# A change to a kernel

A Trainium2 kernel in raw Bass. Each change is traced through the code before it is run; then its result is given, and at the end why.

## The inputs

The reference program's inputs, by name, type and shape:

~~~text
x: float32 [1, 1024, 128]
cond_1024: float32 [1, 128]
ctx_1024: float32 [1, 6404, 128]
L0_xcond_q_mu: float32 [1, 1, 128]
L0_xcond_q_logsig: float32 [1, 1, 128]
L0_xcond_lnkv_g: float32 [128]
L0_xcond_lnkv_b: float32 [128]
L0_xcond_lnq_g: float32 [128]
L0_xcond_lnq_b: float32 [128]
L0_xcond_lnm_g: float32 [128]
L0_xcond_lnm_b: float32 [128]
L0_xcond_lnp_g: float32 [128]
L0_xcond_lnp_b: float32 [128]
L0_xcond_wk: float32 [128, 128]
L0_xcond_bk: float32 [128]
L0_xcond_wv: float32 [128, 128]
L0_xcond_bv: float32 [128]
L0_xcond_wq: float32 [128, 128]
L0_xcond_bq: float32 [128]
L0_xcond_wu: float32 [128, 128]
L0_xcond_bu: float32 [128]
L0_xcond_w1: float32 [128, 128]
L0_xcond_b1: float32 [128]
L0_xcond_w2: float32 [128, 128]
L0_xcond_b2: float32 [128]
L0_ffn_ln1_w: float32 [128]
L0_ffn_ln1_b: float32 [128]
L0_ffn_q_w: float32 [128, 128]
L0_ffn_q_b: float32 [128]
L0_ffn_k_w: float32 [128, 128]
L0_ffn_k_b: float32 [128]
L0_ffn_v_w: float32 [128, 128]
L0_ffn_v_b: float32 [128]
L0_ffn_o_w: float32 [128, 128]
L0_ffn_o_b: float32 [128]
L0_ffn_ln2_w: float32 [128]
L0_ffn_ln2_b: float32 [128]
L0_ffn_router_w: float32 [128, 16]
L0_ffn_fc1_w: float32 [16, 128, 512]
L0_ffn_fc1_b: float32 [16, 512]
L0_ffn_fc2_w: float32 [16, 512, 128]
L0_ffn_fc2_b: float32 [16, 128]
L1_xcond_ln1_w: float32 [128]
L1_xcond_ln1_b: float32 [128]
L1_xcond_ln2_w: float32 [128]
L1_xcond_ln2_b: float32 [128]
L1_xcond_Wq: float32 [1024, 128]
L1_xcond_Wkv: float32 [2048, 128]
L1_xcond_Wo: float32 [128, 1024]
L1_ffn_rW1: float32 [128, 256]
L1_ffn_rb1: float32 [256]
L1_ffn_rW2: float32 [256, 4]
L1_ffn_rb2: float32 [4]
L1_ffn_We1: float32 [4, 128, 512]
L1_ffn_be1: float32 [4, 512]
L1_ffn_We2: float32 [4, 512, 128]
L1_ffn_be2: float32 [4, 128]
~~~

## The kernel

This version passes the check below. Parts that the changes do not touch are left out, as marked.

~~~python
import concourse.bass as bass
from concourse import mybir
from contextlib import ExitStack
F32 = mybir.dt.float32
F32R = mybir.dt.float32r
BF16 = mybir.dt.bfloat16
U32 = mybir.dt.uint32
ALU = mybir.AluOpType
ACT = mybir.ActivationFunctionType
AX = mybir.AxisListType.X
ds = bass.ds
P = 128
D = 128
TOKENS = 1024
TT = TOKENS // P
CTX = 6404
# ... lines 17 to 26 left out
GROUP = 4
# ... lines 28 to 53 left out
class Signal:
    def __init__(self, sem):
        self.sem, self.total = sem, 0
    def at(self, n):
        return self.total + n
    def link(self, engine, instruction):
        self.total += 1
        instruction.then_inc(self.sem, 1)
        engine.wait_ge(self.sem, self.total)
# ... lines 63 to 118 left out
def norms_and_clears(k, once, twice, turned, queries_by_row, keys_by_row, values, zeros, mask, peaks):
    S = {name: k.sig("norms_" + name) for name in ("scaled", "rooted", "cleared", "normed", "turned", "kept", "hidden")}
    step = k.sig("norm_step")
    mean, variance, root = k.moments[:, 0:TT, 0], k.moments[:, 0:TT, 1], k.stat
    with k.nc.Block() as block:
        @block.vector
        def _(v):
# ... lines 126 to 131 left out
            v.tensor_scalar(root[:, 0, 0:TT], variance, 1.0 + EPS, EPS * EPS, ALU.mult, ALU.add).then_inc(S["scaled"].sem, 1)
            v.tensor_scalar(root[:, 1, 0:TT], variance, EPS, None, ALU.add).then_inc(S["scaled"].sem, 1)
# ... lines 134 to 161 left out
        def _(pool):
            pool.wait_ge(S["scaled"].sem, S["scaled"].at(1))
            pool.tensor_tensor(k.stat[:, 2, 0:TT], root[:, 0, 0:TT], k.half[:, 0:TT], ALU.pow).then_inc(S["rooted"].sem, 1)
            pool.memset(values[:], 0.0).then_inc(S["cleared"].sem, 1)
            pool.wait_ge(S["scaled"].sem, S["scaled"].at(2))
# ... lines 167 to 172 left out
def transpose_rows(k, src, dst, gain=None, shift=None):
    turned, kept = k.sig("turned"), k.sig("turned_kept")
    with k.nc.Block() as block:
# ... lines 176 to 188 left out
        def _(act):
            act.wait_ge(turned.sem, turned.at(TT))
            if gain is None:
                act.activation(dst[:, 512:1024], k.ps[:, 1, :], ACT.Copy).then_inc(kept.sem, 1)
# ... lines 193 to 214 left out
RING = 3
def slot_attention(k, A):
# ... lines 217 to 219 left out
    S = {name: k.sig("slot_" + name) for name in (
        "constants", "columns", "rows", "squares", "x", "varied", "rooted", "shifted", "normed", "turned", "kept", "keys", "high",
        "low", "scaled", "biases", "bias_kept", "transposed", "arranged", "combined", "combined_kept", "sigma", "x_varied",
        "x_rooted", "x_normed", "spread", "made", "q_varied", "q_rooted", "q_normed", "q_turned", "q_kept", "q_made", "q_high",
        "q_low", "scored", "largest", "bias", "expd", "copied", "inverted", "subbed", "weighed", "weighed_high",
        "valued", "added", "cleared", "counted", "summed", "vsum", "biased", "rows_biased", "updated", "rows_made", "m_varied", "m_rooted",
# ... lines 226 to 234 left out
    def wait(engine, name, n):
        if n > 0:
            engine.wait_ge(S[name].sem, n)
# ... lines 238 to 241 left out
    with ExitStack() as ctx:
        sb = lambda name, shape, dtype=F32: k.sb(name, shape, dtype, ctx=ctx)
        k_high = sb("k_high", [P, CTX], F32R)
        k_low = sb("k_low", [P, CTX], F32R)
# ... lines 246 to 250 left out
        update = sb("slots_update", [P, TOKENS])
        q_high = sb("q_high", [P, TOKENS], F32R)
        q_low = sb("q_low", [P, TOKENS], F32R)
        probs = sb("slot_probs", [P, RING, TOKENS])
# ... lines 255 to 282 left out
        with nc.Block() as block:
# ... lines 284 to 306 left out
            def _(pe):
# ... lines 308 to 314 left out
                def project(n):
                    wait(pe, "kept", n + 1)
                    wait(pe, "low", n - 1)
# ... lines 318 to 331 left out
                def transpose_values():
                    wait(pe, "scaled", 2)
# ... lines 334 to 346 left out
                def score(it, i):
# ... lines 348 to 352 left out
                    if it == 0 and i % PREP == 0:
                        wait(pe, "low", i // PREP + 1)
# ... lines 355 to 375 left out
                for n in range(PIECES):
# ... lines 377 to 384 left out
                    if n == 1:
                        wait(pe, "scaled", 1)
# ... lines 387 to 392 left out
                for h in range(2):
                    wait(pe, "low", PIECES)
# ... lines 395 to 429 left out
            def _(act):
# ... lines 431 to 454 left out
                def exponential(it, i):
# ... lines 456 to 461 left out
                    wait(act, "added", g - RING + 1)
# ... lines 463 to 479 left out
                for it in range(ITERATIONS):
# ... lines 481 to 484 left out
                    wait(act, "added", (it + 1) * N)
# ... lines 486 to 498 left out
            def _(v):
# ... lines 500 to 519 left out
                    done("low", v.scalar_tensor_tensor(out=k_low[:, at], in0=key_banks[n % 2][:, 0:width_of(n)], scalar=bias[:],
                                                       in1=k_high[:, at].bitcast(F32), op0=ALU.add, op1=ALU.subtract))
# ... lines 522 to 546 left out
                def bound(it, i):
# ... lines 548 to 550 left out
                    wait(v, "largest", g + 1)
                    done("bias", v.tensor_scalar(small[0:n, r, 1:2], small[0:n, r, 0:1], -SLOT_SCALE, None, ALU.mult))
                def subtract(it, i):
                    g, n, r = it * N + i, rows_of_tile(i), i % RING
                    wait(v, "copied", g + 1)
                    wait(v, "added", g - RING + 1)
# ... lines 557 to 562 left out
                        done("scaled", v.tensor_scalar(to[:], k.square(name), k.col("L0_xcond_lnkv_g"), None, ALU.mult))
# ... lines 564 to 608 left out
                for it in range(ITERATIONS):
# ... lines 610 to 616 left out
                    if it == 0:
                        wait(v, "summed", 1)
# ... lines 619 to 652 left out
            def _(pool):
# ... lines 654 to 659 left out
                def weigh(it, i):
                    g, n, r = it * N + i, rows_of_tile(i), i % RING
                    wait(pool, "inverted", g + 1)
                    wait(pool, "added", g - RING + 1)
# ... lines 664 to 721 left out
def causal_parts(k, xaT, spare, context, queries_by_row, keys_by_row, values, zeros, mask, peaks, sent):
    nc = k.nc
    S = {name: k.sig("parts_" + name) for name in ("laid", "projected", "whole", "high", "low", "zeroed")}
    scale = 0
    with nc.Block() as block:
# ... lines 727 to 752 left out
        def _(v):
            v.wait_ge(S["laid"].sem, S["laid"].at(3))
            for n, half in enumerate(halves):
# ... lines 756 to 760 left out
                v.tensor_tensor(values[:, half, :, 0:HD0], by_head(k.ps[:, half, 2 * D:3 * D]),
                                by_head(k.row("L0_ffn_v_b").unsqueeze(1).to_broadcast([P, 4, D])),
                                ALU.add).then_inc(S["low"].sem, 1)
                for m, (whole, rows, high, low) in enumerate(((context, queries_by_row, HIGH, MIXED),
                                                              (spare, keys_by_row, HIGH, OTHER))):
                    v.wait_ge(S["high"].sem, S["high"].at(2 * n + m + 1))
                    v.tensor_tensor(rows[:, half, :, low:low + HD0], by_head(whole[:, half, :]),
                                    rows[:, half, :, high:high + HD0].bitcast(F32),
                                    ALU.subtract).then_inc(S["low"].sem, 1)
            v.wait_ge(S["low"].sem, S["low"].at(6))
        @block.scalar
        def _(act):
            act.wait_ge(S["laid"].sem, S["laid"].at(3))
            for n, half in enumerate(halves):
                for m, (whole, rows, other) in enumerate(((context, queries_by_row, OTHER),
# ... lines 776 to 779 left out
                    act.activation(flat(rows[:, half, :, other:other + HD0]), source,
                                   ACT.Copy).then_inc(S["high"].sem, 1)
# ... lines 782 to 788 left out
    order = [("queries", 0), ("keys", 0)] + [("fill", 0) + f for f in fills] + [("shift", 0)]
# ... lines 790 to 810 left out
def causal_attention(k, hidden, xaT, spare, context, sent):
    nc = k.nc
    with ExitStack() as ctx:
# ... lines 814 to 819 left out
        probs = k.sb("causal_probs", [P, 3, GROUP, TOKENS], ctx=ctx)
# ... lines 821 to 825 left out
        peak = k.sb("causal_peaks", [P, TT, GROUP], ctx=ctx)
        norms_and_clears(k, hidden, spare, xaT, queries_by_row, keys_by_row, values, zeros, mask, peaks)
        causal_parts(k, xaT, spare, context, queries_by_row, keys_by_row, values, zeros, mask, peaks, sent)
        S = {name: k.sig("causal_" + name, True) for name in (
            "made", "taken_vector", "taken_scalar", "piece", "peaked", "negated", "selected", "added", "kept",
            "inverted")}
        ring = [k.ps[:, 2 * n:2 * n + 2, :] for n in range(SLOTS)]
        out = k.ps[:, 6:8, :]
        order = causal_order()
# ... lines 835 to 847 left out
        def wait(engine, name, n):
            if n > 0:
                engine.wait_ge(S[name].sem, S[name].at(n))
        def slot(unit):
            return ring[place[unit] % SLOTS]
        def wait_taken(engine, unit):
            wait(engine, *taken[unit])
        def wait_made(engine, unit):
            wait(engine, "made", place[unit] + 1)
        with nc.Block() as block:
            @block.tensor
            def _(pe):
# ... lines 860 to 869 left out
                def score(unit, g, j, a, b, pair):
                    for n in range(2):
                        h = slice(PART * (2 * pair + n), PART * (2 * pair + n) + USED)
                        last = pe.matmul(slot(unit)[:, n, 0:b - a], keys[g % 2][h, j * P:(j + 1) * P],
                                         queries[g % 2][h, j * P + a:j * P + b], start=True, stop=True)
                    last.then_inc(S["made"].sem, 1)
                def add(g, j):
# ... lines 877 to 880 left out
                    for bank in range(j // 4, 2):
                        a, b = max(j * P, bank * 512), bank * 512 + 512
                        for h in range(GROUP):
                            last = pe.matmul(out[PART * h:PART * h + PART, bank, a - bank * 512:512],
                                             values[:, j, g * GROUP + h, :], probs[:, j % 3, h, a - j * P:b - j * P],
                                             start=j == 0, stop=j == 4 * bank + 3)
                    last.then_inc(S["added"].sem, 1)
                for unit in order:
# ... lines 889 to 905 left out
                    elif kind == "shift":
                        wait(pe, "negated", g + 1)
# ... lines 908 to 916 left out
            def _(v):
                def fill(unit, g, t, a, b, pair):
# ... lines 919 to 921 left out
                    if whole:
                        last = v.reduce_max(peaks[:, t, heads(pair), a // 512], slot(unit)[:, :, 0:whole], axis=AX)
                    if diagonal:
# ... lines 925 to 927 left out
                        for n in range(2):
                            last = v.tensor_tensor_reduce(
                                out=masked[:, 2 * (turn % 4) + n, :], in0=slot(unit)[:, n, whole:whole + P], in1=mask[:], scale=1.0,
# ... lines 931 to 933 left out
                def negate(g):
                    wait(v, *taken[by_vector[[n for n, u in enumerate(by_vector) if u[:2] == ("fill", g)][-1]]])
                    v.reduce_max(peak[:], peaks[:], axis=AX).then_inc(S["peaked"].sem, 1)
                    wait(v, "peaked", g + 1)
                    v.tensor_scalar(queries_by_row[:, :, group_columns(g), ONE], peak[:], -1.0, None,
                                    ALU.mult).then_inc(S["negated"].sem, 1)
                def back(unit, g):
                    wait_made(v, unit)
                    rows = slot(unit).rearrange("p b (t h c) -> p (b t) h c", t=4, h=GROUP)
                    v.reciprocal(inverse[:], rows[:, :, :, HD0]).then_inc(S["inverted"].sem, 1)
                    wait(v, "inverted", g + 1)
# ... lines 945 to 957 left out
            def _(act):
                def keep(unit, tile):
                    wait_made(act, unit)
                    act.activation(tile[:].rearrange("p (b c) -> p b c", b=2), slot(unit),
                                   ACT.Copy).then_inc(S["taken_scalar"].sem, 1)
                def exponential(unit, g, j, a, b, pair):
                    wait_made(act, unit)
                    if a == 0 and pair == 0:
                        wait(act, "added", TT * g + j - 2)
                    act.activation(probs[:, j % 3, heads(pair), a:b], slot(unit)[:, :, 0:b - a], ACT.Exp,
                                   scale=float(HD0) ** -0.5).then_inc(S["taken_scalar"].sem, 1)
                for unit in order:
# ... lines 970 to 976 left out
                    elif kind == "keep":
                        wait(act, "added", TT * (g + 1))
                        act.activation(out_sb[:].rearrange("p (b c) -> p b c", b=2), out,
                                       ACT.Copy).then_inc(S["kept"].sem, 1)
            @block.gpsimd
            def _(pool):
                for g in range(NG):
                    for j in range(TT):
                        wait(pool, "taken_scalar", first_score[g, j])
                        diagonal = probs[:, j % 3, :, 0:P]
# ... lines 987 to 989 left out
def route(k, xt, xtT, router, weights, scatter, gather):
    nc = k.nc
    with ExitStack() as ctx:
# ... lines 993 to 997 left out
        probs = sb("router_probs", [P, TT, E0])
        total = sb("router_total", [P, TT, 1])
        chosen = sb("chosen", [P, TT, 2 * E0])
        before = sb("chosen_before", [P, TT + 1, 2 * E0])
# ... lines 1002 to 1004 left out
        slot = sb("slot", [P, TT, 2])
# ... lines 1006 to 1010 left out
        with nc.Block() as block:
# ... lines 1012 to 1029 left out
            def _(v):
# ... lines 1031 to 1036 left out
                keep(k, v, v.tensor_tensor(probs[:], logits[:], best[:, :, 0:1].to_broadcast([P, TT, E0]),
                                           ALU.subtract))
        made.total += 4
        ready.total += TT
        with nc.Block() as block:
            @block.scalar
            def _(act):
                act.activation(probs[:], probs[:], ACT.Exp).then_inc(exp_s.sem, 1)
            @block.vector
            def _(v):
# ... lines 1047 to 1056 left out
                keep(k, v, v.reduce_sum(total[:].squeeze(2), probs[:], axis=AX))
                keep(k, v, v.reciprocal(total[:], total[:]))
                keep(k, v, v.tensor_tensor(probs[:], probs[:], total[:].to_broadcast([P, TT, E0]), ALU.mult))
        exp_s.total += 1
        with nc.Block() as block:
# ... lines 1062 to 1068 left out
            def _(v):
# ... lines 1070 to 1078 left out
                keep(k, v, v.reduce_sum(slot[:], both(product), axis=AX))
                keep(k, v, v.reduce_sum(kept[:], both(chosen), axis=AX))
                for n in range(2):
                    keep(k, v, v.tensor_tensor(product[:, :, n * E0:(n + 1) * E0], probs[:],
# ... lines 1083 to 1089 left out
                keep(k, v, v.scalar_tensor_tensor(out=flat(slot), in0=flat(placef), scalar=float(CAP), in1=flat(slot),
                                                  op0=ALU.mult, op1=ALU.add))
                keep(k, v, v.tensor_tensor(slot[:], slot[:], kept[:], ALU.mult))
                keep(k, v, v.tensor_copy(gather[:], slot[:]))
                keep(k, v, v.tensor_scalar(kept[:], kept[:], -1.0, 1.0, ALU.mult, ALU.add))
                keep(k, v, v.tensor_tensor(spare[:], spare[:], kept[:], ALU.mult))
                keep(k, v, v.tensor_tensor(slot[:], slot[:], spare[:], ALU.add))
                keep(k, v, v.tensor_copy(scatter[:], slot[:]))
        ready.total += 1
def sixteen_experts(k, A, xt, hidden_rows, weights, scatter, gather, sent, back):
    nc = k.nc
    got = nc.dram_tensor("experts_out", [E0 * CAP, D], F32, kind="Internal").ap()
    RING = 4
    S = {name: k.sig("expert_" + name) for name in (
        "sent", "biases", "bias_scaled", "turned", "input", "up", "gelu", "down", "scaled", "stored", "combined", "summed")}
# ... lines 1105 to 1107 left out
    with ExitStack() as ctx:
# ... lines 1109 to 1119 left out
        with nc.Block() as block:
# ... lines 1121 to 1129 left out
            def _(v):
# ... lines 1131 to 1133 left out
                v.tensor_tensor(k.x[:], k.x[:], hidden_rows[:], ALU.add).then_inc(S["summed"].sem, 1)
                for part in (k.zT[:, 0:LAT0], k.zT[:, REST0:KEYS]):
                    v.tensor_scalar(part, part, k.col("L1_xcond_ln1_w"), k.col("L1_xcond_ln1_b"), ALU.mult,
                                    ALU.add).then_inc(S["summed"].sem, 1)
                v.wait_ge(S["summed"].sem, S["summed"].at(3))
# ... lines 1139 to 1146 left out
        def run(engine, step):
            for e in range(RING):
                step(engine, e, e % 2, e)
            with engine.Fori(1, E0 // RING) as m:
                for q in range(RING):
                    step(engine, m * RING + q, q % 2, q)
        def early(e):
            return isinstance(e, int) and e < 2
# ... lines 1155 to 1160 left out
        def keep_turned(copy, engine, banks):
            for b in banks:
                engine.wait_ge(S["turned"].sem, S["turned"].at(4 * b + 4))
                copy(inputs[:, 4 * b:4 * b + 4, :].rearrange("p e c -> p (e c)"), k.ps[:, b, :]) \
                    .then_inc(S["input"].sem, 1)
        def tensor_step(pe, e, r, q):
# ... lines 1167 to 1170 left out
            if not early(e):
# ... lines 1172 to 1178 left out
        def down(pe, e, r, q):
            pe.wait_ge(S["gelu"].sem, S["gelu"].at(1) + e)
            if not early(e):
                pe.wait_ge(S["scaled"].sem, S["scaled"].at(-1) + e)
# ... lines 1183 to 1186 left out
        def vector_step(v, e, r, q):
            v.wait_ge(S["down"].sem, S["down"].at(1) + e)
            one = lambda tile: tile[:, ds(e, 1), :].squeeze(1)
            v.scalar_tensor_tensor(out=one(result), in0=k.ps[:, 6 + r, 0:D], scalar=KEEP, in1=one(b2), op0=ALU.mult,
                                   op1=ALU.add).then_inc(S["scaled"].sem, 1)
        def scalar_step(act, e, r, q):
            act.wait_ge(S["up"].sem, S["up"].at(1) + e)
            if not early(e):
# ... lines 1195 to 1199 left out
        with nc.Block() as block:
# ... lines 1201 to 1226 left out
            def _(act):
                keep_turned(lambda to, bank: act.activation(to, bank, ACT.Copy), act, (2, 3))
                run(act, scalar_step)
            @block.gpsimd
            def _(pool):
                for m in range(E0 // RING):
                    a = m * RING
                    pool.wait_ge(S["scaled"].sem, S["scaled"].at(a + RING))
# ... lines 1235 to 1272 left out
def dense_experts(k, A, out):
    nc = k.nc
    S = {name: k.sig("dense_" + name, True) for name in (
        "router_loaded", "up_loaded", "down_loaded", "numbered", "varied", "rooted", "normed", "turned", "kept_scalar",
        "kept_vector", "router_up", "router_gelu", "router_down", "taken", "shifted", "expd", "up", "gelu", "down", "added",
# ... lines 1278 to 1280 left out
    def wait(engine, name, n):
        if n > 0:
            engine.wait_ge(S[name].sem, S[name].at(n))
    with ExitStack() as ctx:
# ... lines 1285 to 1298 left out
        probs = sb("dense_probs", [P, TT, E1])
# ... lines 1300 to 1303 left out
        with nc.Block() as block:
            @block.sync
            def _(sp):
# ... lines 1307 to 1312 left out
                for t in range(0, TT, 2):
                    wait(sp, "added", TT * (E1 - 1) + t + 2)
# ... lines 1315 to 1317 left out
            def _(pe):
# ... lines 1319 to 1328 left out
                def down(e):
# ... lines 1330 to 1333 left out
                    if e >= 2:
                        wait(pe, "added", TT * (e - 1))
# ... lines 1336 to 1369 left out
            def _(act):
                wait(act, "turned", 1)
                act.activation(y[:, columns[0]], k.ps[:, 6, :], ACT.Copy).then_inc(S["kept_scalar"].sem, 1)
# ... lines 1373 to 1376 left out
                for e in range(E1):
                    if e == 1:
                        wait(act, "router_down", 1)
                    if e == 2:
                        wait(act, "shifted", 1)
                        act.activation(probs[:], probs[:], ACT.Exp).then_inc(S["expd"].sem, 1)
# ... lines 1383 to 1389 left out
            def _(v):
# ... lines 1391 to 1399 left out
                for h in range(2):
                    wait(v, "rooted", h + 1)
                    for t in halves[h]:
                        last = v.tensor_scalar(normed[:, t, :], k.x[:, t, :], k.moments[:, t, 0:1], k.stat[:, 2, t:t + 1],
                                               ALU.subtract, ALU.mult)
# ... lines 1405 to 1417 left out
                v.tensor_tensor(probs[:], logits[:, :, 0:E1], best[:, :, 0:1].to_broadcast([P, TT, E1]),
                                ALU.subtract).then_inc(S["shifted"].sem, 1)
# ... lines 1420 to 1430 left out
                keep(k, v, v.reduce_sum(total[:].squeeze(2), probs[:], axis=AX))
                keep(k, v, v.reciprocal(total[:], total[:]))
                keep(k, v, v.tensor_tensor(probs[:], probs[:], total[:].to_broadcast([P, TT, E1]), ALU.mult))
                keep(k, v, v.tensor_tensor(probs[:], probs[:], chosen[:, 0], ALU.mult))
                for e in range(E1):
                    for t in range(TT):
                        last = v.scalar_tensor_tensor(out=k.x[:, t, :], in0=be2[:, e, :], scalar=probs[:, t, e:e + 1],
                                                      in1=k.x[:, t, :], op0=ALU.mult, op1=ALU.add)
                    keep(k, v, last)
                for e in range(E1):
                    for t in range(TT):
                        wait(v, "down", 2 * e + t // 4 + 1)
                        if e:
                            wait(v, "added", TT * (e - 1) + t + 1)
                        v.scalar_tensor_tensor(out=k.x[:, t, :],
                                               in0=k.ps[:, 4 + 2 * (e % 2) + t // 4, t % 4 * P:(t % 4 + 1) * P],
                                               scalar=probs[:, t, e:e + 1], in1=k.x[:, t, :], op0=ALU.mult,
                                               op1=ALU.add).then_inc(S["added"].sem, 1)
# ... lines 1449 to 1470 left out
TQ = TT // 2
HALF = TQ * P
BLOCK = 4 * P
# ... lines 1474 to 1487 left out
def perceiver_order():
    order = [("queries", 0), ("produce", 0, 0, None, None)]
# ... lines 1490 to 1496 left out
    order += [("peak", 0), ("shift", 0)]
    for h in range(HALVES):
        g, more = h // 2, h + 1 < HALVES
        ahead = [("fill", h + 1, b, t) for b in range(BLOCKS) for t in range(TQ)] if more else []
        for s in range(BLOCKS):
# ... lines 1502 to 1522 left out
            elif s == LAST:
                adds = [("add", h, i) for i in tiles_of(s - 1)]
                if more:
                    order.append(("peak", h + 1))
# ... lines 1527 to 1540 left out
            if s == CHUNKS + 2 and h:
                order.append(("output", h - 1))
        assert not ahead
    h = HALVES - 1
    order.append(("denominators", h))
    order += [("add", h, i) for i in tiles_of(LAST)]
    order.append(("evacuate", h))
    order += [("invert", h, n) for n in range(CHUNKS)] + [("scale", h), ("output", h)]
    return order
def perceiver_attention(k, A, rows):
# ... lines 1551 to 1557 stand in the diff
    place = {e: n for n, e in enumerate(entries)}
    number = {}
    for kind in ("queries", "scores", "shift", "denominators", "output", "add", "peak", "evacuate", "invert", "scale", "sum",
                 "pool"):
        number.update({e: n + 1 for n, e in enumerate([e for e in order if e[0] == kind])})
    highs = {e: n + 1 for n, e in enumerate([e for e in order if e[0] == "produce" and e[1] is not None])}
    made_values = {e: n + 1 for n, e in enumerate([e for e in order if e[0] == "produce" and e[3] is not None])}
    keys_of = {e[1:3]: n for e, n in highs.items()}
    values_of = {e[3:5]: n for e, n in made_values.items()}
    scored = {e[1:3]: number[e] for e in entries if e[0] == "scores"}
    fills = []
    for e in order:
        if e[0] == "fill":
            fills.append(e)
        elif e[0] == "scores" and e[3] is not None:
            fills.append(e[3])
    fill_number = {e: n for n, e in enumerate(fills)}
    first_fills = BLOCKS * TQ
    with ExitStack() as ctx:
        k_high = k.sb("pair_k_high", [P, RING1, BLOCK], F32R, ctx=ctx)
        k_low = k.sb("pair_k_low", [P, RING1, BLOCK], F32R, ctx=ctx)
# ... lines 1579 to 1583 left out
        probs = k.sb("pair_probs", [P, 2, 4, 2, HALF], ctx=ctx)
        total = k.sb("pair_total", [P, 2, HALF], ctx=ctx)
        pooled = k.sb("pair_total_pool", [P, 3, HALF], ctx=ctx)
# ... lines 1587 to 1589 left out
        peak = k.sb("pair_peak_columns", [P, P + TQ], ctx=ctx)
# ... lines 1591 to 1598 left out
        peak_columns = peak[:].rearrange("p (n c) -> p n c", c=TQ)[:, 0:HD1 // TQ + 1:HD1 // TQ, :]
        def wait(engine, name, n):
            if n > 0:
                engine.wait_ge(S[name].sem, S[name].at(n))
        def slot(e):
            return ring[place[e] % 2]
        def wait_made(engine, e):
            wait(engine, "made", place[e] + 1)
        def width(b):
            return min(BLOCK, KEYS - b * BLOCK)
        def ring_of(g, b):
            return (g * BLOCKS + b) % RING1
        def first_banks(f):
# ... lines 1612 to 1617 stand in the diff
            return probs[:, (h * BLOCKS + i // 4) % 2, i % 4]
        def two_steps_back(h, s):
            return (h, s - 2) if s >= 2 else (h - 1, s - 2 + BLOCKS)
        with nc.Block() as block:
            @block.vector
            def _(v):
                v.memset(one_rows[:].bitcast(F32), 0.0).then_inc(S["cleared"].sem, 1)
                v.memset(peak[:], 0.0).then_inc(S["cleared"].sem, 1)
                wait(v, "cleared", 2)
# ... lines 1627 to 1629 left out
        with nc.Block() as block:
            @block.sync
            def _(sp):
# ... lines 1633 to 1636 left out
                def load_last(g):
                    for n, head in enumerate(heads):
# ... lines 1639 to 1646 left out
                    load_last(g)
            @block.tensor
            def _(pe):
                LOADS = 4 * 16
                def wait_free(e):
                    n = place[e] - 2
                    if n < 0:
                        return
                    old = entries[n]
# ... lines 1656 to 1663 stand in the diff
                        wait(pe, "expd", number[old])
                    elif old[0] == "shift":
                        wait(pe, "shifted", number[old])
                    elif old[0] == "denominators":
                        wait(pe, "denominated", number[old])
                    elif old[0] == "output":
                        wait(pe, "joined", number[old])
                def queries(e, h):
                    wait_free(e)
                    wait(pe, ("weights_even", "weights_odd")[h // 2 % 2], LOADS * (h // 4 + 1))
                    pe.matmul(slot(e)[:, 0, :], wq[:, h // 2 % 2, :], latents[:, h % 2 * HALF:(h % 2 + 1) * HALF], start=True,
                              stop=True).then_inc(S["made"].sem, 1)
                def produce(e, kg, kb, vg, vb):
                    wait_free(e)
                    if kg is not None:
                        wait(pe, ("weights_even", "weights_odd")[kg % 2], LOADS * (kg // 2 + 1))
                        last = pe.matmul(slot(e)[:, 0, 0:width(kb)], wk[:, kg % 2, :],
                                         k.zT[:, kb * BLOCK:kb * BLOCK + width(kb)], start=True, stop=True)
                    if vg is not None:
                        wait(pe, ("weights_even", "weights_odd")[vg % 2], LOADS * (vg // 2 + 1))
                        for t in range(-(-width(vb) // P)):
                            a, n = vb * BLOCK + t * P, min(P, width(vb) - t * P)
                            last = pe.matmul(slot(e)[0:n, 1, t * P:(t + 1) * P], k.zT[:, a:a + n], wv[:, vg % 2, :],
                                             start=True, stop=True)
                    last.then_inc(S["made"].sem, 1)
                def fill(f, head):
                    h, b, t = f[1:]
                    if head == 0:
                        wait(pe, "qhigh", number["queries", h])
                        wait(pe, "high", keys_of[h // 2, b])
# ... lines 1694 to 1696 left out
                        bank = fill_bank(f, head)
                    else:
                        wait(pe, "peaked", 2 * fill_number[f] - 2)
                        bank = first_banks(f)[:, head, :]
                    pe.matmul(bank[:, 0:width(b)], q_high[h % 2][heads[head], t * P:(t + 1) * P],
                              k_high[heads[head], ring_of(h // 2, b), 0:width(b)], start=True,
                              stop=True).then_inc(S["filled"].sem, 1)
                def scores(e, h, i, f):
                    wait_free(e)
                    if i == 0:
# ... lines 1707 to 1713 stand in the diff
                        left = (one_rows[heads[head], 0:n], k_high[heads[head], r, columns],
                                k_low[heads[head], r, columns], k_high[heads[head], r, columns])[m]
                        right = (q_shift, q_high[h % 2], q_high[h % 2], q_low[h % 2])[m][heads[head], :]
                        return pe.matmul(slot(e)[0:n, head, :], left, right, start=m == 0, stop=m == 3)
                    turns = [(head, m) for m in range(4) for head in range(2)]
                    if f is not None:
                        turns = turns_of(PLACES[i % 4])
                    final = [turn for turn in turns if turn[0] != "fill"][-1]
                    for turn in turns:
                        if turn[0] == "fill":
# ... lines 1724 to 1728 left out
                def add(e, h, i):
# ... lines 1730 to 1733 left out
                    if i == 0:
                        wait(pe, "evacuated", h)
                        wait(pe, "peaked", 2 * first_fills)
                    for head in range(2):
                        last = pe.matmul(out[heads[head], :], values[0:n, ring_of(h // 2, i // 4), i % 4, heads[head]],
                                         probs_of(h, i)[0:n, head, :], start=i == 0, stop=i == TILES)
                    last.then_inc(S["added"].sem, 1)
                def shift(e, h):
                    wait_free(e)
                    wait(pe, "negated", number["peak", h])
                    for t in range(TQ):
                        last = pe.transpose(slot(e)[:, 0, t * P:(t + 1) * P], peak[:, t:t + P], k.ident[:])
                    last.then_inc(S["made"].sem, 1)
                def denominators(e, h):
                    wait_free(e)
                    wait(pe, "pooled", number["pool", h, LAST, "third"])
                    for head in range(2):
                        last = pe.matmul(slot(e)[heads[head], 0, :], k.ones[:, 0:HD1], pooled[:, 1 + head], start=True,
                                         stop=True)
                    last.then_inc(S["made"].sem, 1)
                def output(e, h):
                    wait_free(e)
                    wait(pe, "scaled", h + 1)
                    wait(pe, ("wo_even", "wo_odd")[h // 2 % 2], 2 * 16 * (h // 4 + 1))
                    for t in range(TQ):
                        last = pe.matmul(slot(e)[:, 0, t * P:(t + 1) * P], raw[:, t * P:(t + 1) * P], wo[:, h // 2 % 2, :],
# ... lines 1760 to 1772 left out
                        add(e, *e[1:])
                    elif e[0] == "shift":
                        shift(e, *e[1:])
                    elif e[0] == "denominators":
                        denominators(e, *e[1:])
                    elif e[0] == "output":
                        output(e, *e[1:])
            @block.scalar
            def _(act):
                def exponential(e, h, i):
                    n, u = parts_of(i), i % 4
                    wait_made(act, e)
                    old, s = two_steps_back(h, i // 4)
                    if old >= 0 and 4 * s + u <= TILES:
                        wait(act, "added", number["add", old, 4 * s + u])
                        if u == 0:
                            wait(act, "summed", number["sum", old, s, "first"])
                        elif u == 1:
                            if s < LAST:
                                wait(act, "summed", number["sum", old, s, "second"])
                            wait(act, "pooled", number["pool", old, s, "first"])
                        elif u == 2 and s < LAST:
                            wait(act, "pooled", number["pool", old, s, "first"])
                        elif u == 2:
                            wait(act, "summed", number["sum", old, s, "second"])
                        else:
                            wait(act, "pooled", number["pool", old, s, "second"])
                    act.activation(probs_of(h, i)[0:n], slot(e)[0:n], ACT.Exp, scale=1.0 / 8.0).then_inc(S["expd"].sem, 1)
                for e in order:
                    if e[0] == "queries":
                        wait_made(act, e)
                        act.activation(q_high[e[1] % 2][:], slot(e)[:, 0, :], ACT.Copy).then_inc(S["qhigh"].sem, 1)
                    elif e[0] == "produce":
                        kg, kb, vg, vb = e[1:]
                        wait_made(act, e)
# ... lines 1808 to 1813 stand in the diff
                            if width(vb) % P:
                                act.activation(to[0:REST, whole * P:(whole + 1) * P],
                                               slot(e)[0:REST, 1, whole * P:(whole + 1) * P], ACT.Copy)
                            act.activation(to[:, 0:whole * P], slot(e)[:, 1, 0:whole * P],
                                           ACT.Copy).then_inc(S["valued"].sem, 1)
                    elif e[0] == "scores":
                        exponential(e, *e[1:3])
                    elif e[0] == "shift":
                        wait_made(act, e)
                        act.activation(q_shift[:], slot(e)[:, 0, :], ACT.Copy).then_inc(S["shifted"].sem, 1)
                    elif e[0] == "denominators":
                        wait_made(act, e)
                        wait(act, "scaled", e[1])
                        act.activation(inverse[:], slot(e)[:, 0, :], ACT.Copy).then_inc(S["denominated"].sem, 1)
                    elif e[0] == "evacuate":
                        h = e[1]
                        wait(act, "added", number["add", h, TILES])
                        if h:
                            wait_made(act, ("output", h - 1))
                        act.activation(raw[:], out, ACT.Copy).then_inc(S["evacuated"].sem, 1)
            @block.vector
            def _(v):
                def read_fill(f):
                    h, b, t = f[1:]
                    if h == 0:
                        wait(v, "filled", 2 * fill_number[f] + 2)
                        v.reduce_max(peaks[:, :, t, b], first_banks(f)[:, :, 0:width(b)],
                                     axis=AX).then_inc(S["peaked"].sem, 2)
                        return
                    for head in range(2):
                        wait(v, "filled", 2 * fill_number[f] + head + 1)
                        if head == 0 and b == 0 and t == 0:
                            wait(v, "largest", h)
                        v.reduce_max(peaks[:, head, t, b:b + 1], fill_bank(f, head)[:, 0:width(b)],
                                     axis=AX).then_inc(S["peaked"].sem, 1)
                def add_sums(e, h, s, part):
# ... lines 1850 to 1852 left out
                    if s == 0 and part == "first":
                        if h:
                            wait(v, "pooled", number["pool", h - 1, LAST, "second"])
                        v.tensor_copy(total[:], probs_of(h, i)).then_inc(S["summed"].sem, 1)
                        return
                    wait(v, "summed", number[e] - 1)
                    both = slice(0, 1 if part == "second" and s < LAST else 2)
                    v.tensor_tensor(total[0:n, both], total[0:n, both], probs_of(h, i)[0:n, both],
                                    ALU.add).then_inc(S["summed"].sem, 1)
                for e in order:
                    if e[0] == "queries":
                        h = e[1]
                        wait(v, "qhigh", number[e])
                        v.tensor_tensor(q_low[h % 2][:], slot(e)[:, 0, :], q_high[h % 2][:].bitcast(F32),
# ... lines 1867 to 1873 stand in the diff
                                            k_high[:, r, 0:width(kb)].bitcast(F32), ALU.subtract).then_inc(S["low"].sem, 1)
                    elif e[0] == "fill":
                        read_fill(e)
                    elif e[0] == "scores":
                        if e[3] is not None:
                            read_fill(e[3])
                    elif e[0] == "peak":
                        h = e[1]
                        wait(v, "peaked", 2 * fill_number["fill", h, LAST, TQ - 1] + 2)
                        if h:
                            wait_made(v, ("shift", h - 1))
                        v.reduce_max(peak_columns, peaks[:], axis=AX).then_inc(S["largest"].sem, 1)
                        wait(v, "largest", h + 1)
                        v.tensor_scalar(peak_columns, peak_columns, -1.0, None, ALU.mult).then_inc(S["negated"].sem, 1)
                    elif e[0] == "sum":
                        add_sums(e, *e[1:])
                    elif e[0] == "invert":
                        h, n = e[1:]
                        wait(v, "denominated", h + 1)
                        part = inverse[:, n * P:(n + 1) * P]
                        v.reciprocal(part, part).then_inc(S["inverted"].sem, 1)
                    elif e[0] == "output":
                        h = e[1]
                        wait_made(v, e)
                        if h > 1:
                            wait(v, "joined", number[e] - 1)
                        some = rows[:, h % 2 * TQ:(h % 2 + 1) * TQ, :].rearrange("p t d -> p (t d)")
                        v.tensor_tensor(some, some, slot(e)[:, 0, :], ALU.add).then_inc(S["joined"].sem, 1)
                wait(v, "joined", HALVES)
            @block.gpsimd
            def _(pool):
                def add_sums(e, h, s, part):
                    n = number[e]
                    if s == LAST and part == "third":
                        wait(pool, "pooled", n - 1)
                        pool.tensor_tensor(pooled[:, 2], pooled[:, 2], pooled[:, 0], ALU.add).then_inc(S["pooled"].sem, 1)
                        return
                    if s == LAST and part == "second":
                        wait(pool, "summed", number["sum", h, LAST, "second"])
                        wait(pool, "pooled", n - 1)
                        pool.tensor_tensor(pooled[:, 1:3], pooled[:, 1:3], total[:], ALU.add).then_inc(S["pooled"].sem, 1)
                        return
                    wait(pool, "summed", number["sum", h, s, "second"])
                    if s == LAST:
                        wait(pool, "expd", scored[h, 4 * s + 1])
                        wait(pool, "pooled", n - 1)
                        pool.tensor_tensor(pooled[:, 1:3], pooled[:, 1:3], probs_of(h, 4 * s + 1),
                                           ALU.add).then_inc(S["pooled"].sem, 1)
                        return
                    if part == "second":
                        wait(pool, "expd", scored[h, 4 * s + 3])
                        wait(pool, "pooled", n - 1)
                        pool.tensor_tensor(pooled[:, 1:3], pooled[:, 1:3], probs_of(h, 4 * s + 3),
                                           ALU.add).then_inc(S["pooled"].sem, 1)
                        return
                    wait(pool, "expd", scored[h, 4 * s + 2])
                    three = probs[:, (h * BLOCKS + s) % 2].rearrange("p u h n -> p (u h) n")[:, 3:6]
                    if s == 0:
                        if h:
                            wait_made(pool, ("denominators", h - 1))
                        pool.tensor_copy(pooled[:], three).then_inc(S["pooled"].sem, 1)
# ... lines 1935 to 1940 stand in the diff
                    elif e[0] == "scale":
                        h = e[1]
                        wait(pool, "evacuated", h + 1)
                        wait(pool, "inverted", CHUNKS * (h + 1))
                        pool.tensor_tensor(raw[:], raw[:], inverse[:], ALU.mult).then_inc(S["scaled"].sem, 1)
def build(nc, A, out, stages=(1, 2, 3, 4)):
    with ExitStack() as ctx:
        k = Core(nc, ctx)
        k.cols = k.sb("column_parameters", [P, sum(COL_N)])
        k.ident = k.sb("identity", [P, P])
# ... lines 1951 to 1969 left out
def kernel(**inputs):
# ... lines 1971 to 1973 left out
    a = {name: np.asarray(value) for name, value in inputs.items()}
# ... lines 1975 to 2000 left out
    for name, value in laid.items():
# ... lines 2002 to 2009 left out
~~~

## The check

Each version is built for the chip and then run in the instruction-level simulator with its race detector on. The run must end, and the outputs must be finite and agree with the reference within bounds. A version can fail by a data race, a semaphore race, a deadlock, NaN or inf, wrong values, a read of memory that it has not written, or a refusal by the build. The simulator fills memory that was never written with NaN and refuses most reads of bytes that still belong to an earlier tile.

## Change 1, to the kernel above

~~~diff
--- before.py
+++ after.py
@@ -1551,7 +1551,7 @@
     nc = k.nc
     S = {name: k.sig("pair_" + name, True) for name in (
         "cleared", "weights_even", "weights_odd", "wo_even", "wo_odd", "made", "expd", "high", "low", "valued", "qhigh", "qlow", "shifted", "filled", "peaked",
-        "largest", "negated", "added", "summed", "pooled", "denominated", "inverted", "evacuated", "scaled", "joined")}
+        "largest", "raw_keys", "first_low", "negated", "added", "summed", "pooled", "denominated", "inverted", "evacuated", "scaled", "joined")}
     order = perceiver_order()
     ringed = ("queries", "produce", "scores", "shift", "denominators", "output")
     entries = [e for e in order if e[0] in ringed]
@@ -1612,6 +1612,17 @@
             return k.ps[:, 6 - 2 * (fill_number[f] % 2):8 - 2 * (fill_number[f] % 2), :]
         def fill_bank(f, head):
             return k.ps[:, 5 + (2 * fill_number[f] + head) % 3, :]
+        def early(e):
+            return order.index(e) < order.index(("peak", 0))
+        first_keys = {e: n + 1 for n, e in enumerate([e for e in highs if early(e)])}
+        def raw_key(e):
+            return probs[:, 0, (first_keys[e] - 1) % 4, 0]
+        def wait_low(engine, g, b):
+            n = keys_of[g, b]
+            if n <= len(first_keys):
+                wait(engine, "first_low", n)
+            else:
+                wait(engine, "low", n - len(first_keys))
         def parts_of(i):
             return P if i < TILES else REST
         def probs_of(h, i):
@@ -1656,8 +1667,10 @@
                     if old[0] == "queries":
                         wait(pe, "qlow", number[old])
                     elif old[0] == "produce":
-                        if old in highs:
-                            wait(pe, "low", highs[old])
+                        if old in first_keys:
+                            wait(pe, "raw_keys", first_keys[old])
+                        elif old in highs:
+                            wait(pe, "low", highs[old] - len(first_keys))
                         if old in made_values:
                             wait(pe, "valued", made_values[old])
                     elif old[0] == "scores":
@@ -1707,7 +1720,7 @@
                         wait(pe, "qlow", number["queries", h])
                         wait(pe, "shifted", number["shift", h])
                     if i % 4 == 0:
-                        wait(pe, "low", keys_of[h // 2, i // 4])
+                        wait_low(pe, h // 2, i // 4)
                     n = parts_of(i)
                     r, columns = ring_of(h // 2, i // 4), slice(i % 4 * P, i % 4 * P + n)
                     def product(head, m):
@@ -1808,6 +1821,10 @@
                         if kg is not None:
                             act.activation(k_high[:, ring_of(kg, kb), 0:width(kb)], slot(e)[:, 0, 0:width(kb)],
                                            ACT.Copy).then_inc(S["high"].sem, 1)
+                            if e in first_keys:
+                                wait(act, "first_low", first_keys[e] - 4)
+                                act.activation(raw_key(e)[:, 0:width(kb)], slot(e)[:, 0, 0:width(kb)],
+                                               ACT.Copy).then_inc(S["raw_keys"].sem, 1)
                         if vg is not None:
                             whole = width(vb) // P
                             to = values[:, ring_of(vg, vb)].rearrange("p t d -> p (t d)")
@@ -1867,7 +1884,7 @@
                                         ALU.subtract).then_inc(S["qlow"].sem, 1)
                     elif e[0] == "produce":
                         kg, kb = e[1:3]
-                        if kg is not None:
+                        if kg is not None and e not in first_keys:
                             wait(v, "high", highs[e])
                             r = ring_of(kg, kb)
                             v.tensor_tensor(k_low[:, r, 0:width(kb)], slot(e)[:, 0, 0:width(kb)],
@@ -1935,6 +1952,12 @@
                     else:
                         wait(pool, "pooled", n - 1)
                         pool.tensor_tensor(pooled[:], pooled[:], three, ALU.add).then_inc(S["pooled"].sem, 1)
+                for e, n in first_keys.items():
+                    kg, kb = e[1:3]
+                    r = ring_of(kg, kb)
+                    wait(pool, "raw_keys", n)
+                    pool.tensor_tensor(k_low[:, r, 0:width(kb)], raw_key(e)[:, 0:width(kb)],
+                                       k_high[:, r, 0:width(kb)].bitcast(F32), ALU.subtract).then_inc(S["first_low"].sem, 1)
                 for e in order:
                     if e[0] == "pool":
                         add_sums(e, *e[1:])
~~~

### Trace

1. The diff, hunk by hunk.
 - Hunk 1 adds two semaphores, `raw_keys` and `first_low`.
 - Hunk 2 adds `early`, `first_keys`, `raw_key` (the head-0 half of `probs[:, 0, u]`, with u = (n-1) % 4) and `wait_low`.
 - Hunk 3 changes `wait_free`: a ring slot of an early key is freed on `raw_keys`, and later ones on `low` with a reduced count.
 - Hunk 4 makes `scores` use `wait_low` at i % 4 == 0.
 - Hunk 5 makes the scalar engine copy the PSUM key block into `raw_key(e)` after a wait on `first_low` of n-4, and increment `raw_keys`.
 - Hunk 6 makes the vector engine skip the early keys.
 - Hunk 7 makes gpsimd compute `k_low` for the early keys before its pooling loop, and increment `first_low`.

2. Numbering. `highs` is numbered in the sequence of `order`, and `early(e)` keeps the entries before `("peak", 0)`. The early keys are therefore a prefix 1..F of `highs`, and `low` then counts 1.. from key F+1. The vector engine increments `low` once for each non-early key, so `highs[old] - len(first_keys)` and `n - len(first_keys)` both match. The counts close.

3. How large is F? The peak of h = 0 waits for `fill_number["fill", h, LAST, TQ - 1]`, and each fill waits on `high` for `keys_of[h // 2, b]`. Every block of group 0 must therefore be made before the peak, so F is at least BLOCKS. The constants line is left out, but `inverse[:, n * P:(n + 1) * P]` over CHUNKS parts covers HALF = 512 columns, which gives CHUNKS = 4. The intermediate outputs are placed at `s == CHUNKS + 2`, so s = 6 must occur and BLOCKS is at least 7. F = 7 serves as the example; the finding must hold for a larger F too.

4. Shapes and engines. `probs` is [P, 2, 4, 2, 512], so `raw_key` is [128, 512] fp32 and `width(kb)` is at most 512. The scalar engine reads PSUM and writes fp32 to SBUF. The gpsimd operands are `raw_key`, `k_high` bitcast to F32 and `k_low`, all SBUF. The Trainium skill page on PSUM forbids gpsimd a PSUM operand, and here there is none. The operands are legal.

5. Does gpsimd read a finished `k_high`? It waits only on `raw_keys` of n. The scalar engine writes `k_high` first and the raw copy next, and the increment sits on the raw copy. The Trainium skill page on PSUM calls the ScalarE queue strict FIFO. The waited increment belongs to the later instruction of that queue, so the `k_high` write precedes it. The `raw_key` bytes themselves are written by the instruction that increments. This closes.

6. Is the PSUM slot free when PE reuses it? PE waits on `raw_keys` of n, which follows both scalar reads of bank 0 of the slot. The vector engine no longer reads that bank for early keys, and gpsimd reads only the SBUF copy. A value part still waits on `valued`. This closes.

7. Reuse among raw keys. For n = 1..4 the wait count is zero or negative and is skipped, and the slots are 0..3. At n = 5 the scalar engine waits for `first_low` >= 1, so gpsimd has read slot 0. At n = 7 it waits for `first_low` >= 3, which frees slot 2. No cycle arises: gpsimd's task n needs only `raw_keys` n, and the scalar engine needs a task four back. This closes.

8. `k_low` readers and later writers. The score of (h=0, i=0) waits for `first_low` 1, i=4 waits for 2, and i=24 waits for 7. Each tile reads its own block after the matching increment. Where a later key reuses a ring slot, its vector write follows that key's `made`, and PE issued that key after the scores that held the old block, as far as the printed order shows. No new gap follows from the printed lines.

9. Who next writes the scratch bytes? `probs_of(h, i)` is `probs[:, (h * BLOCKS + i // 4) % 2, i % 4]`. For h = 0, i = 0..3 it is `probs[:, 0, 0..3]`, both heads, which contains all four raw slots. The question is whether gpsimd has finished reading slots 0..3 before `exponential` overwrites them.

10. The waits in front of `exponential(e, 0, 0)` are as follows. `wait_made(act, e)` takes it to PE's scores. `two_steps_back(0, 0)` gives old = -1, so the whole `if old >= 0` branch is skipped. On PE, the scores of i = 0 wait on `qlow`, on `shifted`, and through `wait_low` on `first_low` >= 1. The scalar engine itself waited at key F for `first_low` >= F-4, which is 3 for F = 7. Together only tasks 1..3 are known to be complete.

11. With F = 7, the last user of slot 0 is n = 5, of slot 1 n = 6, of slot 2 n = 7 and of slot 3 n = 4. `exponential(0, 0)` writes slot 0 and needs `first_low` >= 5. Only 3 is guaranteed. For any F of at least 5, the last four keys F-3..F occupy the four slots once each, while the wait reaches F-4. The finding does not depend on the exact F.

12. Could another path supply the order? The fills wait on `high`, not on the low parts. The vector peak waits on `peaked`, `negated` follows it, PE's `shift` waits on `negated`, and `shifted` comes from the scalar engine. None of these passes through gpsimd. Previously the low subtraction sat on the vector queue ahead of the peak, and that link is gone. `wait_free` for an early key uses `raw_keys`, a scalar increment. `first_low` is a new name, so lines outside the hunks cannot wait on it. gpsimd's `pooled` increments come only after its new loop, and its first one needs `expd` of `scored[0, 2]`, which is later than the write in question. PE's next `first_low` wait is at i = 4 and asks only for 2. Nothing orders the read of `raw_key` of n = 5 before the scalar write.

13. What would the values be? The fills, peak and transposes lie between the last raw copy and the first exponential, so gpsimd probably finishes first in time and the numbers may be right. That is timing and not ordering, and the race detector is on.

14. Weighing. Counts, legality, PSUM reuse and liveness close. The fault left is gpsimd's read of `probs[:, 0, u, 0]` for the last four early keys against the scalar engine's `act.activation(probs_of(h, i)[0:n], ...)` at h = 0, i = 0..3. It is present on every schedule as an unordered pair, ahead of any wrong value. The forecast is a data race in SBUF, first met at i = 0.

Verdict before the run: it fails with a data race (chance of passing: 9 in 100).

### Result

The version failed with a data race.

~~~text
RaceCondition: Single-core race (core 0)
WRITE(pair_probs_100) without proper synchronization with prior op READ(pair_probs_100) which is Pool instruction #658, but this WRITE is only synchronized with Pool instructions through #656.
Prior Instruction I-39905 :  PL TensorTensor wait:S[slot_bias]>=166 out=[dt.float32r@pair_k_low_92_set+6144:[[8192, 128], [1, 512]]] in=[dt.float32@pair_probs_100_set:[[8192, 128], [1, 512]], dt.float32@pair_k_high_91_set+6144:[[8192, 128], [1, 512]]] op=AluOpType.subtract  update:S[slot_largest]++1
Current Instruction I-29766 : ACT Activation wait:S[slot_summed]>=35 out=[dt.float32@pair_probs_100_set:[[8192, 128], [1, 1024]]] in=[dt.float32@banks_set+1024:[[4096, 128], [1, 1024]], 0, 0.125, 0] func=ActivationFunctionType.Exp  update:S[slot_counted]++1
~~~

## Trying a fix

Steps 9 to 12 found this. `pair_k_low` offset 6144 over `BLOCK` 512 is ring place 12: key 13, `raw_key` slot 0. `Exp` covers Pool only through #656; the read is #658. Before slots 0..3 are overwritten, the scalar engine needs every `first_low`; its queue then covers `i` = 1..3.

~~~diff
--- before.py
+++ after.py
@@ -1796,4 +1796,6 @@
                     n, u = parts_of(i), i % 4
                     wait_made(act, e)
+                    if h == 0 and i == 0:
+                        wait(act, "first_low", len(first_keys))
                     old, s = two_steps_back(h, i // 4)
                     if old >= 0 and 4 * s + u <= TILES:
~~~

The wait puts all gpsimd reads of the scratch before the first exponential. It cannot deadlock on printed lines: gpsimd's loop needs only `raw_keys`, and every early key precedes `("peak", 0)`, hence the first scores. The target is the final count of `first_low`, one increment per early key. The remaining risk is a second fault hidden behind this one, likely in left-out semaphore bookkeeping, but no printed line suggests it. Chance of passing: 91 in 100.

The patched version passed the check.

The run confirms that the wait closes the reported race, though the patched version was not run on a chip. It cures the fault. It orders somewhat more than it must: `i` = 0 also waits for keys 14 and 15, whose scratch is slots 1 and 2; a wait per slot would suffice. Reading ring place 12 as key 13 assumes that the left-out order makes keys block by block; slot 0 agrees with it.

## Why change 1 failed

The code and the message give the rule: when `probs` gets a new tenant, the next writer must be ordered after that tenant's last reader. Before the change the vector engine subtracted straight from PSUM, so nothing read `probs` before the first exponential, and skipping the waits at `old` = -1 was safe.

The Trainium skill's architecture page calls engines independent and unsynchronised access to the same memory a real hazard. On a chip, Exp values could replace a key block before it is read; how often is not run.

The trace in hindsight. Step 11 decided it, with step 12 closing the other paths. Step 3's F = 7 was an example; the message points to 15, and the general form in step 11 covers that. If each key is one Pool instruction, #658 is key 13 and #656 is key 11, which is F - 4 for F = 15. Step 8 rested partly on left-out order lines for later ring reuse. Step 5 leaned on queue order between two ACT writes; the patched version keeps that pattern and no simulator complaint came, which settles nothing about a chip.

To carry over. When idle bytes of a buffer are lent as scratch to another engine, find the first regular writer of those bytes and check that it is ordered, by its own wait or through other waits, after their last scratch reader; a ring wait of n - 4 alone leaves the final four readers unguarded.
